# Two-block MetaFormer with token mixer, state-space mixer and mixture-of-experts layers

A Trainium2 kernel in raw Bass, and a series of changes to it. Each change is traced through the code, then its result is given.

The kernel keeps 16 images in xr as four groups and runs four stages on them in place: a token mixer, a four-expert feed-forward layer, a convolution and state-space mixer, and a second feed-forward layer. SP moves data, PE does the products, ACT the table functions, and DVE and Pool the elementwise work; each engine has its own instruction stream, ordered against the others only by named semaphores. In a feed-forward layer, operands are split into a float32r part and a remainder (w1r, gwr, w2r, xtr, hidr), and 32 tiles of four rows pass 12 hidden chunks through a ring of six slots. A layer norm is shared: DVE computes the moments and raises a variance semaphore, Pool's rstd takes the power -0.5 and raises has_rstd, and DVE then normalises. A Chain counts an engine's own instructions, so that link waits for all counted so far, and stage_end, raised by DVE, separates the stages.

## The inputs

The reference program's inputs, by name, type and shape:

~~~text
x: float32 [16, 32, 32, 96]
L0_conv_Wc: float32 [96, 96]
L0_conv_bc: float32 [96]
L0_conv_Wo: float32 [96, 96]
L0_conv_bo: float32 [96]
L0_conv_W1h: float32 [2, 96]
L0_conv_b1h: float32 [2]
L0_conv_W2h: float32 [1024, 8]
L0_conv_b2h: float32 [1024]
L0_conv_W1w: float32 [2, 96]
L0_conv_b1w: float32 [2]
L0_conv_W2w: float32 [1024, 8]
L0_conv_b2w: float32 [1024]
L0_ffn_gate_w: float32 [96, 4]
L0_ffn_gate_b: float32 [4]
L0_ffn_w1: float32 [4, 96, 384]
L0_ffn_b1: float32 [4, 384]
L0_ffn_w2: float32 [4, 384, 96]
L0_ffn_b2: float32 [4, 96]
L1_conv_W_in: float32 [96, 428]
L1_conv_W_conv: float32 [3, 3, 1, 224]
L1_conv_b_conv: float32 [224]
L1_conv_dt_bias: float32 [12]
L1_conv_A_log: float32 [12]
L1_conv_D_param: float32 [12]
L1_conv_gamma: float32 [192]
L1_conv_beta: float32 [192]
L1_conv_W_out: float32 [192, 96]
L1_ffn_gate_w: float32 [96, 4]
L1_ffn_gate_b: float32 [4]
L1_ffn_w1: float32 [4, 96, 384]
L1_ffn_b1: float32 [4, 384]
L1_ffn_w2: float32 [4, 384, 96]
L1_ffn_b2: float32 [4, 96]
~~~

## The kernel

This version passes the check below. Parts that the changes do not touch are left out, as marked.

~~~python
from contextlib import ExitStack
import concourse.bass as bass
from concourse import mybir
ALU = mybir.AluOpType
ACT = mybir.ActivationFunctionType
AX = mybir.AxisListType
F32 = mybir.dt.float32
F32R = mybir.dt.float32r
P = 128
IMG, SIDE, D = 16, 32, 96
PACK = P // SIDE
G = IMG // PACK
Q = 4
NQ = SIDE // Q
NT = G * NQ
BANK = 512
E0 = 2
SEG = 8
NV = 2 * D + 2 * E0
NEXP, HID = 4, 384
NC = NEXP * HID // P
CPE = HID // P
INNER, NH, HD, NS = 192, 12, 16, 16
CONV = INNER + 2 * NS
XB = CONV + NS
TAPS = 9
CENTRE = TAPS // 2
CONSTS = 4 * P + SIDE + 16
ARENA = 20000
RING = 6
LAG = RING - 1
SPLITS = [0, NC * P, NC * P + NC * D, NC * P + NC * D + 2 * BANK, NC * P + NC * D + (2 + RING) * BANK]
SPLITS.append(SPLITS[-1] + NEXP)
SLOTS = 2
CONVD = CONV + NH
PARTS = [0, 2 * SLOTS * Q * P, 3 * SLOTS * Q * P]
# ... lines 37 to 39 left out
SPLIT = max(SPLITS[-1], PARTS[-1])
POOL_CHUNKS = [1, 3, 5, 7, 9, 11]
HEAD, TAIL = 2 * Q, SIDE // 2
MIXC, FFNC, SSMC = 52, 26, 416
def need(eng, sem, count):
    if not isinstance(count, int) or count > 0:
        eng.wait_ge(sem, count)
def tiles(eng, tile):
    tile(0)
    tile(1)
    with eng.Fori(1, NT // 2 - 1) as pair:
        tile(pair * 2, 0)
        tile(pair * 2 + 1, 1)
    tile(NT - 2)
    tile(NT - 1)
class Chain:
    def __init__(self, eng, sem):
        self.eng, self.sem, self.base, self.n = eng, sem, 0, 0
    def done(self, ins):
        ins.then_inc(self.sem, 1)
        self.n += 1
    def wait(self):
        self.eng.wait_ge(self.sem, self.base + self.n)
    def link(self, ins):
        self.done(ins)
        self.wait()
    def enter(self, i, per):
        self.start = self.base + self.n
        self.base, self.n = i * per + self.start, 0
    def leave(self, rounds, per):
        assert self.n == per, (self.n, per)
        self.base, self.n = self.start + rounds * per, 0
def metaformer(nc, inp, out, stop=9):
    with ExitStack() as ctx:
        def sb(name, shape, dt=F32):
            return ctx.enter_context(nc.sbuf_tensor(name, shape, dt))
        def sem(name):
            return ctx.enter_context(nc.semaphore(name))
        ps = ctx.enter_context(nc.psum_tensor("ps", [P, 8, BANK], F32))
# ... lines 79 to 195 left out
        rr = part(Q, NH, SIDE)
        spare = xn[:, 2 * Q:, :].rearrange("p a b -> p (a b)")
        b_rows, c_apart = (spare[:, n * 2 * Q * P:(n + 1) * 2 * Q * P].rearrange("p (k q t) -> p k q t", k=2, q=Q) for n in range(2))
        const_in, mix_in, ffn_in, x_in = sem("const_in"), sem("mix_in"), sem("ffn_in"), sem("x_in")
        ssm_in, x_out = sem("ssm_in"), sem("x_out")
        dve_chain, pool_chain, act_chain = sem("dve_chain"), sem("pool_chain"), sem("act_chain")
        ones_set, prep_pe, prep_done = sem("ones_set"), sem("prep_pe"), sem("prep_done")
        stage_end, waited = sem("stage_end"), sem("waited")
        var_ready, rstd_ready = sem("var_ready"), sem("rstd_ready")
        m_ln, m_b01_pe, m_b01_ev = sem("m_ln"), sem("m_b01_pe"), sem("m_b01_ev")
        m_v_pe, m_v_ev, m_yb, m_yt_pe, m_yt_ev = (sem(n) for n in ("m_v_pe", "m_v_ev", "m_yb", "m_yt_pe", "m_yt_ev"))
        m_z_pe, m_sub, m_exp, m_at, m_w_pe, m_w_add = (sem(n) for n in ("m_z_pe", "m_sub", "m_exp", "m_at", "m_w_pe", "m_w_add"))
        ffn_sems = []
        for l in range(2):
            ffn_sems.append({n: sem(f"f{l}_{n}") for n in (
                "parts", "ln", "xt_pe", "xt", "gate_pe", "gate_d", "tanh", "up", "gelu", "low", "low_pool", "down", "y_ev", "yt_pe", "comb")})
        s = {n: sem("s_" + n) for n in (
            "ln", "b0_pe", "b0_ev", "hi", "x3", "cv", "cv_th", "cv_ev", "z_pe", "z_th", "z_ev", "raw", "exp_dt", "a", "cs", "ex",
            "w", "folded", "bt", "apart", "r", "xdt", "xw", "xd", "d_pe", "l", "m", "y_pe", "y", "ds_pe", "s1", "state", "u", "gate", "o_pe", "o_add", "var_y", "rstd_y")}
        block = ctx.enter_context(nc.Block())
        def bank(b, n=1):
            return ps[:, b:b + n, :].rearrange("p a b -> p (a b)")
        def experts_due(t, c, lag):
            first, last = (isinstance(t, int) and t == n for n in (0, NT - 1))
            for before in (0, 1):
                e, n = divmod(c - lag + NC * before, CPE)
                if n == CPE - 1 and 0 <= e < NEXP and not (before and (first or c >= NC)):
                    yield before, e
        def layer_norm(dve, ch, src, dst, n, width, which_eps, count, ready, part=None, own=None):
            if part != 1:
                row_stats(dve, ch, src, n, width, which_eps, own or token_norm)
# ... lines 227 to 236 left out
        y_norm = (stats_y, moments_y, s["var_y"], s["rstd_y"])
        def row_stats(dve, ch, src, n, width, which_eps, own):
            sums, mom, has_var, _ = own
            for r in range(n):
# ... lines 241 to 252 left out
        def rstd(pool, n, count, own=None):
            _, mom, has_var, has_rstd = own or token_norm
            pool.wait_ge(has_var, count)
            pool.tensor_tensor(mom[:, 5, 0:n], mom[:, 4, 0:n], half_neg[:, 0:n], ALU.pow).then_inc(has_rstd, 1)
        LN_FFN0 = G
        LN_MIX1 = LN_FFN0 + NT
        LN_FFN1 = LN_MIX1 + NT
        def steps_of_rows(eng, step, enter=None, leave=None, weights=None):
            for r in range(-HEAD, TAIL):
                if r == 0 and weights:
                    weights()
                step(0, r)
            with eng.Fori(0, G - 1) as g:
                if enter:
                    enter(g)
                for r in range(TAIL, TAIL + SIDE):
                    step(g, r)
                if leave:
                    leave()
            for r in range(TAIL + SIDE * (G - 1), SIDE * G + TAIL):
                step(0, r)
        def row(g, r, lag):
            i = r - lag
            return i if not isinstance(g, int) or 0 <= i < G * SIDE else None
        def quad(g, r, lag):
            i = row(g, r, lag)
            return None if i is None or i % Q else i // Q
        T_AHEAD, U_LAG = 3, 11
        BETWEEN = (T_AHEAD + U_LAG) // Q + 1
        def before_t(g, k):
            return g * (3 * NQ) + (k + 2 * (max(0, k - (BETWEEN - 1)) if isinstance(g, int) else k - (BETWEEN - 1)))
        def before_u(g, c):
            return g * (3 * NQ) + (2 * c + (min(c + BETWEEN, NT) if isinstance(g, int) else c + BETWEEN))
        def split(eng, ch, src, dst):
            ch.link(eng.tensor_copy(dst[:, 0], src))
            return eng.tensor_tensor(dst[:, 1], src, dst[:, 0].bitcast(F32), ALU.subtract)
        @block.sync
        def _(sp_):
            sp_.dma_start(consts[:, :], inp["consts"]).then_inc(const_in, 16)
            for g in range(G):
                if g:
                    sp_.wait_ge(x_in, 64 * g)
                for b in range(PACK):
                    sp_.dma_start(xr[b * SIDE:(b + 1) * SIDE, g, :, :],
                                  inp["x"][g * PACK + b].rearrange("h w d -> w h d")).then_inc(x_in, 16)
                if g == 0:
                    sp_.dma_start(wc[0:D, 0:D], inp["Wc"]).then_inc(mix_in, 16)
                    sp_.dma_start(wc[0:D, D:D + 1], inp["bc"]).then_inc(mix_in, 16)
                    sp_.dma_start(wo_t[0:D, :], inp["WoT"]).then_inc(mix_in, 16)
                    sp_.dma_start(bo[D:D + 1, :], inp["bo"]).then_inc(mix_in, 16)
                    sp_.dma_start(rhs0[0:D + 1, 2 * D:NV], inp["W1T"]).then_inc(mix_in, 16)
                    sp_.wait_ge(ones_set, 1)
                    for m in range(2):
                        for c in range(SEG):
                            sp_.dma_start(w2z[8 * c:8 * c + 8, m, c * P:(c + 1) * P], inp["W2T"][m, c]).then_inc(mix_in, 16)
                        sp_.dma_start(w2z[64:65, m, :], inp["b2z"][m]).then_inc(mix_in, 16)
            def ffn_weights(l):
                w = inp["ffn"][l]
                sp_.dma_start(w1[0:D, :].rearrange("p (e h) -> p e h", h=HID), w["w1"].rearrange("e d h -> d e h")).then_inc(ffn_in, 16)
                sp_.dma_start(w1[D:D + 1, :], w["b1"]).then_inc(ffn_in, 16)
                sp_.dma_start(w2[:, :, :], w["w2"].rearrange("e (c p) d -> p (e c) d", p=P)).then_inc(ffn_in, 16)
                sp_.dma_start(b2[:, :], w["b2T"]).then_inc(ffn_in, 16)
                sp_.dma_start(gw[0:D, :], w["gate_w"]).then_inc(ffn_in, 16)
                sp_.dma_start(gw[D:D + 1, :], w["gate_b"]).then_inc(ffn_in, 16)
            ffn_weights(0)
            if stop >= 3:
                sp_.wait_ge(stage_end, 1)
                sp_.dma_start(wz0[0:D, :, :], inp["Win_z"]).then_inc(ssm_in, 16)
                sp_.dma_start(wtap0[0:D, CENTRE, CONV:CONV + NH], inp["Win_dt"]).then_inc(ssm_in, 16)
                for n in range(2):
                    sp_.dma_start(wtap0[D + n:D + n + 1, CENTRE, CONV:CONV + NH], inp["dt_bias"]).then_inc(ssm_in, 16)
                sp_.dma_start(winx[0:D, :], inp["Win_x"]).then_inc(ssm_in, 16)
                for n in range(2):
                    sp_.dma_start(wtap0[D + n:D + n + 1, CENTRE, 0:CONV], inp["b_conv"]).then_inc(ssm_in, 16)
                sp_.dma_start(wcv[0:D, :, :], inp["W_conv"].partition_broadcast(D)).then_inc(ssm_in, 16)
                sp_.dma_start(a_log, inp["A_log"].partition_broadcast(P)).then_inc(ssm_in, 16)
                sp_.dma_start(d_par, inp["D_param"].partition_broadcast(P)).then_inc(ssm_in, 16)
                sp_.dma_start(gamma[0:D, :], inp["gamma"]).then_inc(ssm_in, 16)
                sp_.dma_start(beta[0:D, :], inp["beta"]).then_inc(ssm_in, 16)
                sp_.dma_start(wout[0:D, :, :], inp["W_out"]).then_inc(ssm_in, 16)
            if stop >= 4:
                sp_.wait_ge(stage_end, 2)
                ffn_weights(1)
            if stop < 4:
                sp_.wait_ge(stage_end, stop)
            sp_.wait_ge(ffn_in, 96)
            for g in range(G):
                if stop >= 4:
                    sp_.wait_ge(ffn_sems[1]["comb"], (g + 1) * NQ * NEXP)
                for b in range(PACK):
                    sp_.dma_start(out[g * PACK + b].rearrange("h w d -> w h d"),
                                  xr[b * SIDE:(b + 1) * SIDE, g, :, :]).then_inc(x_out, 16)
            if stop >= 4:
                sp_.wait_ge(stage_end, 4)
            sp_.wait_ge(x_out, 16 * IMG)
        @block.gpsimd
        def _(pool):
            ch = Chain(pool, pool_chain)
            def ffn_parts(l):
                pool.wait_ge(ffn_in, 96 * (l + 1))
                ch.link(split(pool, ch, w1[:, :], w1r[0:D + 1]))
                ch.link(split(pool, ch, gw[:, :], gwr[0:D + 1]))
                split(pool, ch, w2[:, :, :], w2r).then_inc(ffn_sems[l]["parts"], 1)
            def ffn(f, ln_before):
                def tile(t, par=None):
                    par = t % 2 if par is None else par
                    last = isinstance(t, int) and t == NT - 1
                    for n, c in enumerate(POOL_CHUNKS):
                        pool.wait_ge(f["gelu"], t * NC + (c + 1))
                        r = c % RING
                        pool.tensor_tensor(hidr[:, 1, r, :], hid[:, r, :], hidr[:, 0, r, :].bitcast(F32), ALU.subtract).then_inc(f["low_pool"], 1)
                        if n == 0 and not last:
                            rstd(pool, Q, t + (ln_before + 2))
                        if ln_before == LN_FFN0 and isinstance(t, int) and t == NT - 2:
                            fold(n)
                def fold(n):
                    if n == 0:
                        pool.wait_ge(ssm_in, 16 * 13)
                        ch.link(pool.tensor_scalar(winx[0:D, :], winx[0:D, :], 0.5, None, ALU.mult))
                        ch.done(pool.tensor_scalar(wz0[0:D, :, :], wz0[0:D, :, :], 0.5, None, ALU.mult))
                    for t in range(2 * n, min(2 * n + 2, TAPS)):
                        ch.done(pool.tensor_tensor(wtap0[0:D, t, 0:CONV], winx[0:D, :], wcv[0:D, t, :], ALU.mult))
                    if 2 * n < TAPS <= 2 * n + 2:
                        ch.wait()
                        pool.sem_inc(s["folded"], 1)
                rstd(pool, Q, ln_before + 1)
                tiles(pool, tile)
            ch.done(pool.memset(half_neg[:, :], -0.5))
            ch.link(pool.memset(yt[:, :, :], 1.0))
            pool.memset(w2z[:, :, :], 0.0).then_inc(ones_set, 1)
            with pool.Fori(0, G) as g:
                rstd(pool, SIDE, g + 1)
            if stop >= 2:
                ffn_parts(0)
                ffn(ffn_sems[0], LN_FFN0)
            if stop >= 3:
                pool.wait_ge(stage_end, 2)
                edges = rounded[:, :, 0:PARTS[2]].rearrange("p s (a w) -> p s a w", w=SIDE).bitcast(F32)
                for w in (0, SIDE - 1):
                    ch.link(pool.memset(edges[:, :, :, w:w + 1], 0.0))
                ch.done(pool.memset(b_rows, 0.0))
                ch.link(pool.memset(xbc[:, :, :, CONV:XB], 0.0))
                pool.memset(rest[D:D + 2, :, :].bitcast(F32), 1.0).then_inc(ones_set, 1)
                pool.wait_ge(ones_set, 2)
                def steps_from(g, c, i):
                    if i == 0:
                        pool.wait_ge(s["a"], g * NQ + (c + 1))
                    need(pool, s["d_pe"], g * SIDE + (Q * c + i + 1 - Q))
                    pool.tensor_tensor(
                        rr[:, i, :, :], av[:, c % 2, i, :].unsqueeze(2).to_broadcast([P, NH, SIDE]),
                        tri.unsqueeze(1).to_broadcast([P, NH, SIDE]), ALU.mult).then_inc(s["r"], 1)
                def images_apart(g, c):
                    pool.wait_ge(s["bt"], g * NQ + (c + 1))
                    own = whole.rearrange("p (b n) -> p b n", b=PACK).unsqueeze(1)
                    def spread(dst, src, n):
                        dst = dst.rearrange("p q (b n) -> p q b n", b=PACK)[:, :, :, 0:n]
                        shape = [P, Q, PACK, n]
                        return pool.tensor_tensor(dst, src.unsqueeze(2).to_broadcast(shape), own[:, :, :, 0:n].to_broadcast(shape), ALU.mult)
                    spread(b_apart[:, c % 2], bt[:, :, :], SIDE)
                    spread(c_apart[:, c % 2], ct[:, c % 2], SIDE)
                    spread(b_rows[:, c % 2], xbc[:, c % 2, :, INNER:INNER + NS], NS).then_inc(s["apart"], 1)
                def scaled(c, dst, by, done):
                    xs = xbc[:, c % 2, :, 0:INNER].rearrange("p q (h e) -> p q h e", e=HD)
                    pool.tensor_tensor(dst[:, c % 2], xs, by.unsqueeze(3).to_broadcast([P, Q, NH, HD]), ALU.mult).then_inc(s[done], 1)
                def decayed(g, i):
                    pool.wait_ge(s["state"], g * SIDE + (i + 1))
                    if i % Q == 0:
                        pool.wait_ge(s["ex"], g * NQ + (i // Q + 1))
                    pool.tensor_tensor(st1[:, :, :], st[:, :, :],
                                       ex3[:, i // Q % 2, 2, i % Q, :].unsqueeze(2).to_broadcast([P, NH, HD]), ALU.mult).then_inc(s["s1"], 1)
# ... lines 423 to 429 left out
                    if (c := quad(g, r, 5)) is not None:
                        steps_from(g, c, 1)
                        pool.wait_ge(s["w"], g * NQ + (c + 1))
                        scaled(c, xw, wdt[:, :, :], "xw")
                        scaled(c, xd, d_par.unsqueeze(1).to_broadcast([P, Q, NH]), "xd")
                    if (c := quad(g, r, 6)) is not None:
                        steps_from(g, c, 2)
                    if (c := quad(g, r, 7)) is not None:
                        steps_from(g, c, 3)
                    if (c := quad(g, r, 9)) is not None:
                        rstd(pool, Q, g * NQ + (c + 1), y_norm)
                    if (k := quad(g, r, -6)) is not None:
                        rstd(pool, Q, g * NQ + (LN_MIX1 + k + 1))
                steps_of_rows(pool, step)
            if stop >= 4:
                pool.wait_ge(s["cv"], G * SIDE)
                pool.wait_ge(s["z_pe"], 2 * NT)
                ffn_parts(1)
                ffn(ffn_sems[1], LN_FFN1)
        @block.scalar
        def _(act):
            act.sem_inc(m_b01_ev, 2)
            with act.Fori(0, G) as g:
                def evacuate(k, dst):
                    act.wait_ge(m_b01_pe, g * (2 * NQ) + (k + 1))
                    act.copy(dst, bank(k % 2)[0:dst.shape[0], 0:dst.shape[1]]).then_inc(m_b01_ev, 1)
                evacuate(0, xt0[0:D, 0:BANK])
                for r in range(SIDE // 2):
                    q = r // 2 + 1
                    if r % 2 == 0 and q < NQ:
                        evacuate(q, xt0[0:D, q % 2 * BANK:(q % 2 + 1) * BANK])
                    act.wait_ge(m_v_pe, g * (SIDE // 2) + (r + 1))
                    act.copy(vc[:, 2 * r:2 * r + 2, :], bank(2 + r % 2).rearrange("p (a b) -> p a b", a=2)[:, :, 0:NV]).then_inc(m_v_ev, 1)
# ... lines 463 to 469 left out
            def ffn(f):
                def tile(t, par=None):
                    def y_out(t, e):
                        act.wait_ge(f["down"], t * NC + CPE * (e + 1))
                        need(act, f["yt_pe"], t * NEXP + (e - 1))
                        act.activation(yte[0:D, e % 2, :], bank(2 + e % 2)[0:D, :], ACT.Identity, bias=b2[:, e:e + 1]).then_inc(f["y_ev"], 1)
                    for c in range(NC):
                        act.wait_ge(f["up"], t * NC + (c + 1))
                        need(act, f["down"], t * NC + (c + 1 - RING))
                        act.activation(hidr[:, 0, c % RING, :], bank(c % 2), ACT.Gelu)
                        act.activation(hid[:, c % RING, :], bank(c % 2), ACT.Gelu).then_inc(f["gelu"], 1)
                        if c == 1:
                            act.wait_ge(f["gate_d"], t + 1)
                            act.activation(gth[:, :, :], gd[:, :, :], ACT.Tanh, scale=0.5).then_inc(f["tanh"], 1)
                        for before, e in experts_due(t, c, LAG + 1):
                            y_out(t - before, e)
                    if isinstance(t, int) and t == NT - 1:
                        for c in range(NC, 2 * NC):
                            for before, e in experts_due(t, c, LAG + 1):
                                y_out(t, e)
                tiles(act, tile)
            if stop >= 2:
                act.wait_ge(stage_end, 1)
                act.wait_ge(ffn_in, 16 * 6)
                ffn(ffn_sems[0])
            if stop >= 3:
# ... lines 496 to 499 left out
                def spread(g, k):
                    act.wait_ge(s["b0_pe"], before_t(g, k) + 1)
                    act.copy(x3[0:D, 0, 0, k % SLOTS, :], bank(0)[0:D, :]).then_inc(s["hi"], 1)
                def moved(dst, src, side):
                    dst, src = (a.rearrange("p s (a w) -> p s a w", w=SIDE) for a in (dst, src))
                    to, frm = (slice(1, SIDE), slice(0, SIDE - 1)) if side < 0 else (slice(0, SIDE - 1), slice(1, SIDE))
                    return act.copy(dst[:, :, :, to], src[:, :, :, frm].bitcast(F32))
                third = [slice(n * SIDE, (n + 1) * SIDE) for n in range(4)]
                def shift_most(g, k):
                    act.wait_ge(s["b0_ev"], before_t(g, k) + 2)
                    moved(x3[0:D, :, 1, k % SLOTS, :], x3[0:D, :, 0, k % SLOTS, :], -1)
                    moved(x3[third[3], :, 0, k % SLOTS, :], x3[third[0], :, 0, k % SLOTS, :], 1)
# ... lines 512 to 517 left out
                def conv_tanh(g, i):
                    act.wait_ge(s["cv"], g * SIDE + (i + 1))
                    need(act, s["cv_ev"], g * SIDE + i)
                    act.activation(th[:, 0:CONV], bank(1 + i % 2)[:, 0:CONV], ACT.Tanh).then_inc(s["cv_th"], 1)
                def decays(g, c):
                    act.wait_ge(s["cs"], g * NQ + (c + 1))
                    act.activation(ex3[:, c % 2, :, :, :].rearrange("p a b c -> p (a b c)"), bank(7)[:, 0:3 * Q * NH], ACT.Exp).then_inc(s["ex"], 1)
                def pair_decay(g, i):
                    act.wait_ge(s["d_pe"], g * SIDE + (i + 1))
                    act.activation(ll[:, i % 2, :, :].rearrange("p a b -> p (a b)"), bank(4)[:, 0:NH * SIDE], ACT.Exp).then_inc(s["l"], 1)
                def z_tanh(g, q, n):
                    act.wait_ge(s["z_pe"], g * (2 * NQ) + (2 * q + n + 1))
                    need(act, s["z_ev"], g * (2 * NQ) + (2 * q + n))
                    act.activation(thz[0:D, :], bank(3)[0:D, :], ACT.Tanh).then_inc(s["z_th"], 1)
                def affine(g, c, n):
                    act.wait_ge(s["b0_pe"], before_u(g, c) + (n + 1))
                    act.activation(g4[0:D, n, :], bank(0)[0:D, :], ACT.Identity, bias=beta[0:D, n:n + 1], scale=gamma[0:D, n:n + 1]).then_inc(s["b0_ev"], 1)
# ... lines 535 to 564 left out
        def _(pe):
# ... lines 566 to 568 left out
            def apart():
                pe.sem_inc(waited, 1)
                held[0] += G
            pe.matmul(bank(5)[0:D + 1, 0:D], wc[0:D, 0:D + 1], wo_t[0:D, :], start=True, stop=True).then_inc(prep_pe, 1)
            pe.wait_ge(prep_done, 1)
            with pe.Fori(0, G) as g:
                def bank01(k):
                    pe.wait_ge(m_b01_ev, g * (2 * NQ) + (k + 1))
                def to_columns(q):
                    pe.wait_ge(m_ln, g * NQ + (q + 1))
                    bank01(q)
                    for i in range(Q):
                        ins = pe.transpose(bank(q % 2)[0:D, i * P:(i + 1) * P], xn[:, Q * q + i, :], ident)
                    ins.then_inc(m_b01_pe, 1)
# ... lines 583 to 606 left out
                for m in range(2):
                    pe.wait_ge(m_at, g * 2 + (m + 1))
                    for q in range(NQ):
# ... lines 610 to 614 left out
                        for i in range(Q):
                            w = Q * q + i
                            for b in range(PACK):
                                pb = slice(b * SIDE, (b + 1) * SIDE)
                                val = vh[pb, w, :] if m == 0 else vc[pb, w, 0:D]
                                ins = pe.matmul(bank(2 * m + q % 2)[pb, i * D:(i + 1) * D], at[pb, m, :, w], val, start=True, stop=True)
                        ins.then_inc(m_b01_pe if m == 0 else m_w_pe, 1)
            def product(dst, left, right, start=True, stop=True):
                pe.matmul(dst, left[0], right[0], start=start, stop=False)
                pe.matmul(dst, left[1], right[0], start=False, stop=False)
                return pe.matmul(dst, left[0], right[1], start=False, stop=stop)
            def halves(a):
                return a[:, 0], a[:, 1]
            def ffn(f):
                def x_in_columns(t):
                    pe.wait_ge(f["ln"], t + 1)
                    need(pe, f["xt"], t)
                    for i in range(Q):
                        ins = pe.transpose(bank(4)[0:D, i * P:(i + 1) * P], xn4[:, i, :], ident)
                    ins.then_inc(f["xt_pe"], 1)
                def y_in_rows(t, e):
                    pe.wait_ge(f["y_ev"], t * NEXP + (e + 1))
                    need(pe, f["comb"], t * NEXP + (e - 1))
                    for i in range(Q):
                        ins = pe.transpose(bank(6 + e % 2)[:, i * D:(i + 1) * D], yte[0:D, e % 2, i * P:(i + 1) * P], ident[0:D, 0:D])
                    ins.then_inc(f["yt_pe"], 1)
                def up(t, par, c):
                    need(pe, f["gelu"], t * NC + (c - 1))
                    product(bank(c % 2), halves(w1r[0:D + 1, :, c * P:(c + 1) * P]), halves(xtr[0:D + 1, :, par, :])).then_inc(f["up"], 1)
                def down(t, c):
                    e, n = divmod(c, CPE)
                    if n == 0:
                        need(pe, f["y_ev"], t * NEXP + (e - 1))
                    mine = [x for x in range(NC) if (x in POOL_CHUNKS) == (c in POOL_CHUNKS)]
                    pe.wait_ge(f["low_pool" if c in POOL_CHUNKS else "low"], t * len(mine) + (mine.index(c) + 1))
                    product(bank(2 + e % 2)[0:D, :], halves(w2r[:, :, c, :]), halves(hidr[:, :, c % RING, :]), n == 0, n == CPE - 1).then_inc(f["down"], 1)
                def tile(t, par=None):
                    first, last = (isinstance(t, int) and t == n for n in (0, NT - 1))
                    par = t % 2 if par is None else par
                    if first:
                        x_in_columns(t)
                    pe.wait_ge(f["xt"], t + 1)
                    for c in range(2 * NC if last else NC):
                        if c < NC:
                            up(t, par, c)
                        if c == 0:
                            for i in range(Q):
                                ins = product(bank(5)[:, i * NEXP:(i + 1) * NEXP], halves(xtr[0:D + 1, :, par, i * P:(i + 1) * P]), halves(gwr[0:D + 1, :, :]))
                            ins.then_inc(f["gate_pe"], 1)
                        if LAG <= c < NC + LAG:
                            down(t, c - LAG)
                        elif c < LAG and not first:
                            down(t - 1, NC + c - LAG)
                        if c == 5 and not last:
                            x_in_columns(t + 1)
                        for before, e in experts_due(t, c, LAG + 2):
                            y_in_rows(t - before, e)
                pe.wait_ge(f["parts"], 1)
                tiles(pe, tile)
            if stop >= 2:
                pe.wait_ge(stage_end, 1)
                ffn(ffn_sems[0])
            if stop >= 3:
                def to_columns(g, k):
                    pe.wait_ge(s["ln"], g * NQ + (k + 1))
                    pe.wait_ge(s["b0_ev"], before_t(g, k) + 1)
                    for i in range(Q):
                        ins = pe.transpose(bank(0)[0:D, i * P:(i + 1) * P], xn[:, k % 2 * Q + i, :], ident)
                    ins.then_inc(s["b0_pe"], 1)
                def conv(g, i):
                    h = i % SIDE
                    if h == 0:
                        pe.wait_ge(s["x3"], g * NQ + (i // Q + 1))
                    if h % Q == Q - 1 and h < SIDE - 1:
                        pe.wait_ge(s["x3"], g * NQ + (i // Q + 2))
                    need(pe, s["cv_ev"], g * SIDE + (i - 1))
                    rows = [y for y in (0, -1, 1) if 0 <= h + y < SIDE]
                    dst = bank(1 + i % 2)
                    for y in rows:
# ... lines 694 to 702 left out
                        ins = pe.matmul(dst[:, 0:c], rest[0:k, slot, tokens], wrest[0:k, y + 1, 0:c], start=False, stop=(y == rows[-1]))
                    ins.then_inc(s["cv"], 1)
                def z_columns(g, q, n):
                    need(pe, s["z_ev"], g * (2 * NQ) + (2 * q + n))
                    if n == 0:
                        need(pe, s["o_add"], g * NQ + (q - 2))
                    product(bank(3)[0:D, :], halves(wz[0:D, :, n, :]), halves(x3[0:D, :, 0, q % SLOTS, :])).then_inc(s["z_pe"], 1)
                def sums(g, c):
                    pe.wait_ge(s["a"], g * NQ + (c + 1))
# ... lines 712 to 745 left out
                def project(g, c):
                    pe.wait_ge(s["gate"], g * NQ + (c + 1))
                    last = 2 * (c + 3)
                    pe.wait_ge(s["z_ev"], g * (2 * NQ) + (min(last, 2 * NT) if isinstance(g, int) else last))
                    for i in range(Q):
                        for n in range(2):
                            ins = pe.matmul(bank(3)[:, i * D:(i + 1) * D], g4[0:D, n, i * P:(i + 1) * P], wout[0:D, n, :], start=(n == 0), stop=(n == 1))
                    ins.then_inc(s["o_pe"], 1)
                def step(g, r):
# ... lines 755 to 764 left out
                    if (i := row(g, r, 6)) is not None:
                        scan(g, i)
                    if (c := quad(g, r, 5)) is not None:
                        sums(g, c)
                    if (c := quad(g, r, U_LAG)) is not None:
                        u_columns(g, c, 1)
                    if (c := quad(g, r, 14)) is not None:
                        project(g, c)
                    if (i := row(g, r, 5)) is not None:
                        pairs(g, i)
                steps_of_rows(pe, step, weights=lambda: pe.wait_ge(prep_done, 2))
            if stop >= 4:
                pe.wait_ge(stage_end, 3)
                ffn(ffn_sems[1])
            pe.wait_ge(waited, held[0])
        def mixer1(dve, ch):
            dve.wait_ge(ssm_in, 16 * 13)
            dve.wait_ge(act_chain, 1)
            ch.done(dve.tensor_scalar(neg_a, a_exp, -1.0, None, ALU.mult))
            ch.done(dve.tensor_scalar(wtap0[D:D + 2, CENTRE, 0:CONV], wtap0[D:D + 2, CENTRE, 0:CONV], 0.5, None, ALU.mult))
            def conv_silu(g, i):
                b = bank(1 + i % 2)
                dve.wait_ge(s["cv_th"], g * SIDE + (i + 1))
                ch.done(dve.tensor_copy(dtr[:, i // Q % 2, i % Q, :], b[:, CONV:CONV + NH]))
                dve.scalar_tensor_tensor(xbc[:, i // Q % 2, i % Q, 0:CONV], th[:, 0:CONV], 1.0, b[:, 0:CONV], ALU.add, ALU.mult).then_inc(s["cv_ev"], 1)
            def weigh(g, c):
                dve.wait_ge(s["ex"], g * NQ + (c + 1))
                dve.tensor_tensor(wdt[:, :, :], dt[:, c % 2, :, :], ex3[:, c % 2, 1, :, :], ALU.mult).then_inc(s["w"], 1)
            def attend(g, i):
                dve.wait_ge(s["l"], g * SIDE + (i + 1))
                ch.link(dve.tensor_tensor(gmk, bank(4)[:, NH * SIDE:NH * SIDE + SIDE], tri, ALU.mult))
                dve.tensor_tensor(mm[:, i % 2, :, :], ll[:, i % 2, :, :], gmk.unsqueeze(1).to_broadcast([P, NH, SIDE]), ALU.mult).then_inc(s["m"], 1)
# ... lines 797 to 822 left out
            def time_steps(g, q):
# ... lines 824 to 834 left out
                dve.tensor_tensor(av[:, q % 2, :, :], dt[:, q % 2, :, :], neg_a.unsqueeze(1).to_broadcast([P, Q, NH]), ALU.mult).then_inc(s["a"], 1)
            def low(g, k):
                dve.wait_ge(s["hi"], g * NQ + (k + 1))
                dve.tensor_tensor(x3[0:D, 1, 0, k % SLOTS, :], bank(0)[0:D, :], x3[0:D, 0, 0, k % SLOTS, :].bitcast(F32), ALU.subtract).then_inc(s["b0_ev"], 1)
            def z_silu(g, q, n):
                dve.wait_ge(s["z_th"], g * (2 * NQ) + (2 * q + n + 1))
                need(dve, s["gate"], g * NQ + (q - 1))
                dve.scalar_tensor_tensor(szt[0:D, q % 2, n, :], thz[0:D, :], 1.0, bank(3)[0:D, :], ALU.add, ALU.mult).then_inc(s["z_ev"], 1)
            def gate(g, c):
                dve.wait_ge(s["b0_ev"], before_u(g, c) + 3)
                dve.wait_ge(s["z_ev"], g * (2 * NQ) + (2 * c + 2))
                ch.done(dve.tensor_tensor(g4[0:D, 0, :], g4[0:D, 0, :], szt[0:D, c % 2, 0, :], ALU.mult))
                dve.tensor_tensor(g4[0:D, 1, :], g4[0:D, 1, :], szt[0:D, c % 2, 1, :], ALU.mult).then_inc(s["gate"], 1)
            def quad_rows(g, k):
                group = g + k // NQ
                return xr[:, group, k % NQ * Q:(k % NQ + 1) * Q, :]
            def add_output(g, c):
                dve.wait_ge(s["o_pe"], g * NQ + (c + 1))
                rows = quad_rows(g, c)
                dve.tensor_tensor(rows, rows, bank(3)[:, 0:Q * D].rearrange("p (a b) -> p a b", b=D), ALU.add).then_inc(s["o_add"], 1)
            def norm_y(g, c, part):
                if part == 0:
                    ch.wait()
                layer_norm(dve, ch, lambda n: yy[:, c % 2, n, :], lambda n: u4[:, n, :], Q, INNER, 1e-5, g * NQ + (c + 1), s["u"], part, y_norm)
            def norm_x(g, k, part):
                layer_norm(dve, ch, lambda n: quad_rows(g, k)[:, n, :], lambda n: xn[:, k % 2 * Q + n, :], Q, D, 1e-6, g * NQ + (LN_MIX1 + k + 1), s["ln"], part)
# ... lines 861 to 917 left out
        def _(dve):
# ... lines 919 to 928 left out
            def normalise(g):
                dve.wait_ge(x_in, g * 64 + 64)
                layer_norm(dve, ch, lambda r: xr[:, g, r, :], lambda r: xn[:, r, :], SIDE, D, 1e-6, g + 1, m_ln)
            def group(g):
# ... lines 933 to 938 left out
                for m in range(2):
                    z = bank(6 - 2 * m, 2).rearrange("p (i j) -> p i j", j=SIDE)
                    dve.wait_ge(m_z_pe, g * 2 + (m + 1))
                    ch.link(dve.tensor_reduce(row_max, z, AX.X, ALU.max))
                    dve.tensor_tensor(sc[:, :, :], z, row_max.unsqueeze(2).to_broadcast([P, SIDE, SIDE]), ALU.subtract).then_inc(m_sub, 1)
                    dve.wait_ge(m_exp, g * 2 + (m + 1))
                    ch.link(dve.tensor_reduce(row_sum, at[:, m, :, :], AX.X, ALU.add))
# ... lines 946 to 965 left out
            def ffn(f, ln_before):
                def token_rows(t):
                    return xr[:, :, :, :].rearrange("p g h d -> p (g h) d").rearrange("p (t q) d -> p t q d", q=Q)[:, t, :, :]
                def norm(t, part):
                    layer_norm(dve, ch, lambda r: token_rows(t)[:, r, :], lambda r: xn4[:, r, :], Q, D, 1e-5, t + (ln_before + 1), f["ln"], part)
                def combine(t, par, e):
                    dve.wait_ge(f["yt_pe"], t * NEXP + (e + 1))
                    need(dve, f["comb"], t * NEXP + e)
                    for i in range(Q):
                        row = token_rows(t)[:, i, :]
                        ins = dve.scalar_tensor_tensor(row, bank(6 + e % 2)[:, i * D:(i + 1) * D], gm[:, par, i, e:e + 1], row, ALU.mult, ALU.add)
                    ins.then_inc(f["comb"], 1)
                def over(a):
                    return a.unsqueeze(2).to_broadcast([P, Q, NEXP])
                def gate_distance(t):
                    sco = bank(5)[:, 0:Q * NEXP].rearrange("p (a b) -> p a b", b=NEXP)
                    dve.wait_ge(f["gate_pe"], t + 1)
                    ch.link(dve.tensor_reduce(gcol[:, 0, :], sco, AX.X, ALU.max))
                    dve.tensor_tensor(gd[:, :, :], sco, over(gcol[:, 0, :]), ALU.subtract).then_inc(f["gate_d"], 1)
                def gate_rank(t):
                    dve.wait_ge(f["gate_d"], t + 1)
                    other = gd[:, :, :].unsqueeze(2).to_broadcast([P, Q, NEXP, NEXP])
                    own = gd[:, :, :].unsqueeze(3).to_broadcast([P, Q, NEXP, NEXP])
# ... lines 989 to 993 left out
                def gate_exp(t):
                    dve.wait_ge(f["tanh"], t + 1)
                    ch.link(dve.tensor_scalar(gn[:, :, :], gth[:, :, :], -1.0, 1.0, ALU.mult, ALU.add))
                    ch.link(dve.reciprocal(gn[:, :, :], gn[:, :, :]))
# ... lines 998 to 1000 left out
                def gate_weights(t, par):
                    ch.link(dve.tensor_reduce(gcol[:, 2, :], gn[:, :, :], AX.X, ALU.add))
                    ch.link(dve.scalar_tensor_tensor(gcol[:, 3, :], gcol[:, 1, :], 1e-9, gcol[:, 2, :], ALU.mult, ALU.add))
                    ch.link(dve.reciprocal(gcol[:, 0, :], gcol[:, 3, :]))
                    ch.done(dve.tensor_tensor(gm[:, par, :, :], gn[:, :, :], over(gcol[:, 0, :]), ALU.mult))
                def columns(t, par):
                    dve.wait_ge(f["xt_pe"], t + 1)
                    need(dve, f["up"], t * NC - NC)
                    split(dve, ch, bank(4)[0:D, :], xtr[0:D, :, par, :]).then_inc(f["xt"], 1)
                def tile(t, par=None):
                    first, last = (isinstance(t, int) and t == n for n in (0, NT - 1))
                    par = t % 2 if par is None else par
                    if not isinstance(t, int):
                        ch.enter(t - 2, FFNC)
                    for c in range(2 * NC if last else NC):
                        if c < NC and c not in POOL_CHUNKS:
                            dve.wait_ge(f["gelu"], t * NC + (c + 1))
                            r = c % RING
                            dve.tensor_tensor(hidr[:, 1, r, :], hid[:, r, :], hidr[:, 0, r, :].bitcast(F32), ALU.subtract).then_inc(f["low"], 1)
                        if c == 0:
                            gate_distance(t)
                            if not last:
                                norm(t + 1, 0)
                        if c == 2:
                            gate_rank(t)
                            if not last:
                                norm(t + 1, 1)
                        if c == 6:
                            gate_exp(t)
                            gate_weights(t, par)
                        if c == 7 and not last:
                            columns(t + 1, 1 - par)
                        for before, e in experts_due(t, c, LAG + 3):
                            if e == 0:
                                ch.wait()
                            combine(t - before, 1 - par if before else par, e)
                    if not isinstance(t, int):
                        if par == 0:
                            assert ch.n == FFNC, ch.n
                            ch.base, ch.n = ch.start, 0
                        else:
                            ch.leave(NT - 4, FFNC)
                dve.wait_ge(stage_end, 1 if ln_before == LN_FFN0 else 3)
                ch.done(dve.memset(xtr[D:D + 1, 0, :, :].bitcast(F32), 1.0))
                ch.done(dve.memset(xtr[D:D + 1, 1, :, :].bitcast(F32), 0.0))
                norm(0, 0)
                norm(0, 1)
                columns(0, 0)
                tiles(dve, tile)
                dve.wait_ge(f["comb"], NT * NEXP)
            dve.sem_inc(stage_end, 1)
            if stop >= 2:
                ffn(ffn_sems[0], LN_FFN0)
                dve.sem_inc(stage_end, 1)
            if stop >= 3:
                mixer1(dve, ch)
                dve.sem_inc(stage_end, 1)
            if stop >= 4:
                ffn(ffn_sems[1], LN_FFN1)
                dve.sem_inc(stage_end, 1)
_INPUTS = ["consts", "x", "Wc", "bc", "WoT", "bo", "W1T", "W2T", "b2z", "Win_z", "Win_dt", "dt_bias", "Win_x", "b_conv",
           "W_conv", "A_log", "D_param", "gamma", "beta", "W_out"]
_FFN = ["w1", "b1", "w2", "b2T", "gate_w", "gate_b"]
def kernel(**inputs):
# ... lines 1065 to 1073 left out
    def mixing(w):
        return w.reshape(SEG, P, SEG).transpose(0, 2, 1)
# ... lines 1076 to 1095 left out
    aps = {x: nc.dram_tensor(x, v.shape, mybir.dt.from_np(v.dtype), kind="ExternalInput").ap() for x, v in arrays.items()}
    out = nc.dram_tensor("out", (IMG, SIDE, SIDE, D), F32, kind="ExternalOutput").ap()
# ... lines 1098 to 1103 left out
~~~

## The check

Each version is built for the chip and then run in the instruction-level simulator with its race detector on. The run must end, and the outputs must be finite and agree with the reference within bounds. A version can fail by a data race (a PSUM bank conflict among them), a semaphore race, a deadlock, NaN or inf, wrong values, a read of memory that it has not written, or a refusal by the build. The simulator fills memory that was never written with NaN and refuses most reads of bytes that still belong to an earlier tile.

## Change 1, to the kernel above

~~~diff
--- before.py
+++ after.py
@@ -208,7 +208,7 @@
         ffn_sems = []
         for l in range(2):
             ffn_sems.append({n: sem(f"f{l}_{n}") for n in (
-                "parts", "ln", "xt_pe", "xt", "gate_pe", "gate_d", "tanh", "up", "gelu", "low", "low_pool", "down", "y_ev", "yt_pe", "comb")})
+                "ln", "xt_pe", "xt", "gate_pe", "gate_d", "tanh", "up", "gelu", "low", "low_pool", "down", "y_ev", "yt_pe", "comb")})
         s = {n: sem("s_" + n) for n in (
             "ln", "b0_pe", "b0_ev", "hi", "x3", "cv", "cv_th", "cv_ev", "z_pe", "z_th", "z_ev", "raw", "exp_dt", "a", "cs", "ex",
             "w", "folded", "bt", "apart", "r", "xdt", "xw", "xd", "d_pe", "l", "m", "y_pe", "y", "ds_pe", "s1", "state", "u", "gate", "o_pe", "o_add", "var_y", "rstd_y")}
@@ -283,9 +283,6 @@
             return g * (3 * NQ) + (k + 2 * (max(0, k - (BETWEEN - 1)) if isinstance(g, int) else k - (BETWEEN - 1)))
         def before_u(g, c):
             return g * (3 * NQ) + (2 * c + (min(c + BETWEEN, NT) if isinstance(g, int) else c + BETWEEN))
-        def split(eng, ch, src, dst):
-            ch.link(eng.tensor_copy(dst[:, 0], src))
-            return eng.tensor_tensor(dst[:, 1], src, dst[:, 0].bitcast(F32), ALU.subtract)
         @block.sync
         def _(sp_):
             sp_.dma_start(consts[:, :], inp["consts"]).then_inc(const_in, 16)
@@ -348,11 +345,6 @@
         @block.gpsimd
         def _(pool):
             ch = Chain(pool, pool_chain)
-            def ffn_parts(l):
-                pool.wait_ge(ffn_in, 96 * (l + 1))
-                ch.link(split(pool, ch, w1[:, :], w1r[0:D + 1]))
-                ch.link(split(pool, ch, gw[:, :], gwr[0:D + 1]))
-                split(pool, ch, w2[:, :, :], w2r).then_inc(ffn_sems[l]["parts"], 1)
             def ffn(f, ln_before):
                 def tile(t, par=None):
                     par = t % 2 if par is None else par
@@ -383,7 +375,6 @@
             with pool.Fori(0, G) as g:
                 rstd(pool, SIDE, g + 1)
             if stop >= 2:
-                ffn_parts(0)
                 ffn(ffn_sems[0], LN_FFN0)
             if stop >= 3:
                 pool.wait_ge(stage_end, 2)
@@ -442,9 +433,6 @@
                         rstd(pool, Q, g * NQ + (LN_MIX1 + k + 1))
                 steps_of_rows(pool, step)
             if stop >= 4:
-                pool.wait_ge(s["cv"], G * SIDE)
-                pool.wait_ge(s["z_pe"], 2 * NT)
-                ffn_parts(1)
                 ffn(ffn_sems[1], LN_FFN1)
         @block.scalar
         def _(act):
@@ -669,7 +657,6 @@
                             x_in_columns(t + 1)
                         for before, e in experts_due(t, c, LAG + 2):
                             y_in_rows(t - before, e)
-                pe.wait_ge(f["parts"], 1)
                 tiles(pe, tile)
             if stop >= 2:
                 pe.wait_ge(stage_end, 1)
@@ -777,6 +764,9 @@
                 pe.wait_ge(stage_end, 3)
                 ffn(ffn_sems[1])
             pe.wait_ge(waited, held[0])
+        def split(dve, ch, src, dst):
+            ch.link(dve.tensor_copy(dst[:, 0], src))
+            return dve.tensor_tensor(dst[:, 1], src, dst[:, 0].bitcast(F32), ALU.subtract)
         def mixer1(dve, ch):
             dve.wait_ge(ssm_in, 16 * 13)
             dve.wait_ge(act_chain, 1)
@@ -1041,8 +1031,12 @@
                         else:
                             ch.leave(NT - 4, FFNC)
                 dve.wait_ge(stage_end, 1 if ln_before == LN_FFN0 else 3)
+                dve.wait_ge(ffn_in, 96 if ln_before == LN_FFN0 else 192)
                 ch.done(dve.memset(xtr[D:D + 1, 0, :, :].bitcast(F32), 1.0))
                 ch.done(dve.memset(xtr[D:D + 1, 1, :, :].bitcast(F32), 0.0))
+                ch.done(split(dve, ch, w1[:, :], w1r[0:D + 1]))
+                ch.done(split(dve, ch, w2[:, :, :], w2r))
+                ch.link(split(dve, ch, gw[:, :], gwr[0:D + 1]))
                 norm(0, 0)
                 norm(0, 1)
                 columns(0, 0)
~~~

The change moves the splits of w1, w2 and gw from Pool to DVE, ahead of norm(0, 0), and removes the "parts" semaphores with their wait on PE. Two things are to be checked: whether f["xt"] orders PE's first reads of w1r, gwr and w2r after DVE's splits, and whether all mixer1 accesses to the memory under them end before the second layer's splits.

DVE issues two row memsets and then three splits of two instructions each. All eight increment dve_chain, and `ch.link(split(dve, ch, gw[:, :], gwr[0:D + 1]))` waits for the whole count. Only then do norm(0, 0), norm(0, 1) and columns(0, 0) follow, and the last of these raises f["xt"] to 1. PE's first tile has `pe.wait_ge(f["xt"], t + 1)` in front of up, the gate products and down, so its reads of w1r, gwr and w2r follow the splits. The sources are loaded too: six DMAs of 16 make 96 per layer, matching the waits for 96 and 192.

In mixer1, PE's conv and z_columns read rest and x3, and the unchanged kernel takes their memory as free on the counts of s["cv"] and s["z_pe"]. DVE's second splits stand behind mixer1 in its own stream. There conv_silu waits for s["cv_th"] up to G * SIDE = 128, which ACT raises after s["cv"], and z_silu waits for s["z_th"] up to 2 * NT = 64, raised after s["z_pe"]. DVE has therefore observed the same two counts that Pool's removed waits named, and the memory is free.

Verdict: it passes the check.

Result: the version passed the check.

## Change 2, to the kernel above

~~~diff
--- before.py
+++ after.py
@@ -1041,8 +1041,12 @@
                         else:
                             ch.leave(NT - 4, FFNC)
                 dve.wait_ge(stage_end, 1 if ln_before == LN_FFN0 else 3)
+                dve.wait_ge(ffn_in, 96 if ln_before == LN_FFN0 else 192)
                 ch.done(dve.memset(xtr[D:D + 1, 0, :, :].bitcast(F32), 1.0))
                 ch.done(dve.memset(xtr[D:D + 1, 1, :, :].bitcast(F32), 0.0))
+                ch.done(split(dve, ch, w1[:, :], w1r[0:D + 1]))
+                ch.done(split(dve, ch, w2[:, :, :], w2r))
+                ch.link(split(dve, ch, gw[:, :], gwr[0:D + 1]))
                 norm(0, 0)
                 norm(0, 1)
                 columns(0, 0)
~~~

The change makes DVE wait for ffn_in and split w1, w2 and gw into w1r, w2r and gwr before norm(0, 0), while Pool's ffn_parts stays. Two things are to be checked: whether DVE's accesses to w1r, w2r and gwr are ordered against Pool's writes of them, and whether PE's first reads come after the splits of both engines.

Pool's ffn_parts(0) waits for ffn_in at 96 and splits w1: a tensor_copy writes w1r[:, 0], then a subtraction reads w1r[:, 0] and writes w1r[:, 1]. These two raise pool_chain, which Pool's own Chain waits for, and the later w2 split raises "parts", which PE waits for. DVE waits for stage_end, which DVE itself raises, and for ffn_in at 96, the count that also releases Pool. Neither wait covers a Pool split.

The next Pool signal meant for DVE is the has_rstd of `rstd(pool, Q, ln_before + 1)`, and that pow waits for the variance of norm(0, 0), which DVE issues after its splits. So DVE's first tensor_copy into w1r[:, 0] is unordered against Pool's subtraction that reads the same bytes. This is a data race on the first split.

PE is covered on both sides: `pe.wait_ge(f["parts"], 1)` follows Pool's linked w1 and gw splits and its w2 split, and f["xt"] follows DVE's link. Those waits stand on PE and do not hold DVE's write back.

Verdict: it fails with a data race.

Result: the version failed with a data race.

~~~text
RaceCondition: Single-core race (core 0)
WRITE(rounded) without proper synchronization with prior op READ(rounded) which is Pool instruction #17, but this WRITE is only synchronized with Pool instructions through #15.
Prior Instruction I-166 :  PL TensorTensor wait:S[pool_chain]>=3 out=[dt.float32r@rounded_set+6788:[[13576, 97], [1, 1536]]] in=[dt.float32@w1_set:[[1536, 97], [1, 1536]], dt.float32@rounded_set:[[13576, 97], [1, 1536]]] op=AluOpType.subtract  update:S[pool_chain]++1
Current Instruction I-11989 : DVE TensorCopy out=[dt.float32r@rounded_set:[[13576, 97], [1, 1536]]] in=[dt.float32@w1_set:[[1536, 97], [1, 1536]]]  update:S[dve_chain]++1
~~~

## Change 3, to the kernel above

~~~diff
--- before.py
+++ after.py
@@ -669,7 +669,6 @@
                             x_in_columns(t + 1)
                         for before, e in experts_due(t, c, LAG + 2):
                             y_in_rows(t - before, e)
-                pe.wait_ge(f["parts"], 1)
                 tiles(pe, tile)
             if stop >= 2:
                 pe.wait_ge(stage_end, 1)
~~~

The change removes PE's wait on f["parts"] before tiles(pe, tile), and leaves Pool's splits and their increment in place. Two things are to be checked: whether f["xt"] orders PE's first reads of w1r and gwr after Pool's splits of w1 and gw, and whether some semaphore that PE waits on orders its first read of w2r in down after Pool's split of w2.

ffn_parts closes the splits of w1 and gw with ch.link, so Pool waits for their completion before going on. Behind the w2 split, ffn issues `rstd(pool, Q, ln_before + 1)`, with count 5 in the first layer and 69 in the second. Its pow yields the factor by which norm(0, 1) normalises, signalled through has_rstd. DVE runs columns(0, 0) after norm(0, 1) and there raises f["xt"] to 1. PE waits for that before up and the gate products, so its reads of w1r and gwr follow both splits.

In the w2 split the copy is linked, while the subtraction raises only "parts". The pow is queued behind it. By the Trainium skill's GPSIMD Engine Reference, a Q7 core starts an instruction after finishing its share of the one before, and an instruction completes when all eight cores have. The subtraction and the pow both span 128 partitions, so has_rstd proves the subtraction complete. The same path through f["xt"] reaches PE, whose first down comes at c = LAG = 5, after that wait.

Verdict: it passes the check.

Result: the version passed the check.
